# A change to a kernel

A Trainium2 kernel in raw Bass. Each change is traced through the code before it is run; then its result is given, and at the end why.

## The inputs

From the reference program:

~~~python
kernel_name = 'mk_decoder_preln_d2_seqx_r8_51af06'
~~~

The reference program's inputs, by name, type and shape:

~~~text
x: float32 [32, 128, 128]
ctx_1024: float32 [32, 128, 128]
itok_S_0_31: int32 [128]
L0_attn_W_DQ: float32 [64, 8]
L0_attn_W_UQ: float32 [8, 64]
L0_attn_W_DKV: float32 [128, 8]
L0_attn_W_UKV: float32 [16, 128]
L0_attn_W_QR: float32 [64, 8]
L0_attn_W_KR: float32 [64, 8]
L0_attn_W_O: float32 [8, 8]
L0_attn_q_norm_w: float32 [8]
L0_attn_k_norm_w: float32 [8]
L0_xattn_Wq: float32 [128, 128]
L0_xattn_Wkv: float32 [128, 16]
L0_xattn_Wc: float32 [128, 128]
L0_ffn_wf: float32 [128, 128]
L0_ffn_uf: float32 [128, 128]
L0_ffn_bf: float32 [128]
L0_ffn_wi: float32 [128, 128]
L0_ffn_ui: float32 [128, 128]
L0_ffn_bi: float32 [128]
L0_ffn_wc: float32 [128, 128]
L0_ffn_uc: float32 [128, 128]
L0_ffn_bc: float32 [128]
L0_ffn_wo: float32 [128, 128]
L0_ffn_uo: float32 [128, 128]
L0_ffn_bo: float32 [128]
L0_ffn_in_c: float32 [128]
L1_attn_Wq: float32 [128, 128]
L1_attn_bq: float32 [128]
L1_attn_Wk: float32 [128, 128]
L1_attn_bk: float32 [128]
L1_attn_Wv: float32 [128, 128]
L1_attn_bv: float32 [128]
L1_attn_Wp: float32 [128, 128]
L1_attn_bp: float32 [128]
L1_attn_Wo: float32 [128, 128]
L1_attn_bo: float32 [128]
L1_attn_u: float32 [1, 16, 1, 8]
L1_attn_v: float32 [1, 16, 1, 8]
L1_ffn_w_gate: float32 [16, 128]
L1_ffn_w1_e: float32 [16, 64, 128]
L1_ffn_w3_e: float32 [16, 64, 128]
L1_ffn_w2_e: float32 [16, 128, 64]
L1_ffn_w1_s: float32 [128, 128]
L1_ffn_w3_s: float32 [128, 128]
L1_ffn_w2_s: float32 [128, 128]
~~~

## The kernel

This version passes the check below. Parts that the changes do not touch are left out, as marked.

~~~python
from contextlib import ExitStack
import concourse.bass as bass
from concourse import mybir
F32 = mybir.dt.float32
BF16 = mybir.dt.bfloat16
I32 = mybir.dt.int32
ALU = mybir.AluOpType
ACT = mybir.ActivationFunctionType
AX = mybir.AxisListType
NB, S, D = 32, 128, 128
H, HD = 16, 8
R, PT = 4, 4
GW = 32
# ... lines 14 to 17 left out
STACK, USED = 64, 48
# ... lines 19 to 23 left out
C_ID, C_CAUSAL, C_HEAD, C_REP, C_SIN = 0, 128, 256, 272, 400
C_TIE_G, C_TIE_E, C_PARTS = 528, 544, 800
C_END = 802
EX, FW = 16, 64
TILES = EX * FW // 128 + 1
class Phase:
    pass
def wait(eng, sem, count):
    if isinstance(count, int) and count <= 0:
        return
    eng.wait_ge(sem, count)
def at(i, n=1):
    return bass.ds(i, n)
MANY = 99
def body_pairs(eng, body, tail=1):
# ... lines 39 to 46 left out
def body_quads(eng, body, tail=1):
# ... lines 48 to 64 left out
def decoder(nc, t, out):
    with ExitStack() as ctx:
        def sb(name, shape, dt=F32):
            return ctx.enter_context(nc.sbuf_tensor(name, shape, dt))
        def sems(prefix, names):
            return [ctx.enter_context(nc.semaphore(f"{prefix}_{n}")) for n in names.split()]
        X = sb("X", [S, NB, D])
        consts = sb("consts", [128, C_END])
        ident = consts[:, C_ID:C_ID + 128]
        identb = sb("identb", [128, 128], BF16)
        causal4 = sb("causal4", [128, PT, 128], BF16)
        psum = ctx.enter_context(nc.psum_tensor("psum", [128, 8, 512], F32))
        bank = [psum[:, i, :] for i in range(8)]
# ... lines 78 to 82 left out
        rstd = sb("rstd", [S, 1])
        minus_half = sb("minus_half", [S, 32])
        xn = sb("xn", [S, 1, D])
        xnT = sb("xnT", [D, S])
        squares = sb("squares", [S, 2 * H, HD])
# ... lines 88 to 115 left out
        wblk = sb("wblk", [128, 4, H, HD])
# ... lines 117 to 120 left out
        KEYS = 192
        ctxT = sb("ctxT", [D, NB, S])
# ... lines 123 to 126 left out
        BOTH = 128
        one_rows = sb("one_rows", [128, 1])
        k3T = sb("k3T", [128, 2, 2 * BOTH])
        key_top = sb("key_top", [128, KEYS], BF16)
        key_rest = sb("key_rest", [128, KEYS])
        kstack = sb("kstack", [128, 4, KEYS], BF16)
        v8 = sb("v8", [S, 4, 3, GW])
        wx = sb("wx", [D, 4, D])
# ... lines 135 to 148 left out
        seqT = sb("seqT", [D, NB, S])
# ... lines 150 to 158 left out
        pos_rows = sb("pos_rows", [S, 2, H, S + 1])
        pos_score = sb("pos_score", [S, 2, H, S])
# ... lines 161 to 163 left out
        stats4 = sb("stats4", [S, 4, 6])
        meanvar4 = sb("meanvar4", [S, 2, 4, 2])
        vareps4 = sb("vareps4", [S, NB])
# ... lines 167 to 173 stand in the diff
        projected = yT[:, 0:16, :].rearrange("s (a w) (h d) -> s a w h d", a=4, h=H)
        causalT4 = yT[:, 16:18, :].rearrange("s a k -> s (a k)").bitcast(BF16).rearrange("s (p k) -> s p k", p=PT)
        keysT = seqT[:, 0:16, :].rearrange("k a s -> k (a s)").bitcast(BF16).rearrange("k (a t s) -> k a t s", a=4, t=H // 2)
        shiftedT = seqT[:, 16:24, :].rearrange("k a s -> k (a s)").bitcast(BF16).rearrange("k (a t s) -> k a t s", a=2, t=H // 2)
        w_gate = sb("w_gate", [D, EX])
        w_up1 = sb("w_up1", [D, TILES, 128])
        w_up3 = sb("w_up3", [D, TILES, 128])
        w_down = sb("w_down", [128, TILES, D])
        spread = probs[0:3 * EX, :, :, :].rearrange("e a p k -> e (a p) k")
        spreadb = sb("spreadb", [128, TILES - 1, 128], BF16)
# ... lines 184 to 193 left out
        scores_space = pos_score[:, :, :, :].rearrange("s a h k -> s (a h k)")
# ... lines 195 to 202 left out
        rows_space = pos_rows[:, :, :, :].rearrange("s a h k -> s (a h k)")
# ... lines 204 to 206 left out
        ld = Phase()
        [ld.x, ld.w, ld.c, ld.b, ld.g, ld.d, ld.e, ld.f] = sems("ld", "x w c b g d e f")
        k0 = Phase()
        [k0.zero, k0.ones, k0.half, k0.kvzero, k0.wqx, k0.cast, k0.qnws, k0.qkw, k0.fold, k0.carry, k0.mask] = sems(
            "k0", "zero ones half kvzero wqx cast qnws qkw fold carry mask")
        A = Phase()
        [A.proj, A.sq, A.ms, A.mse, A.rr, A.qn, A.qtop, A.kn1, A.kn2, A.kn, A.ktop, A.split, A.hs, A.v,
         A.qT_ps, A.qT, A.kT_ps, A.kT, A.s, A.mx, A.nm, A.again_ps, A.again, A.s2, A.p, A.o, A.on,
         A.x] = sems(
            "a", "proj sq ms mse rr qn qtop kn1 kn2 kn ktop split hs v qT_ps qT kT_ps kT s mx nm again_ps again s2 p o "
            "on x")
        norm = sems("norm", "stats aggr var rstd xn xnT_ps xnT")
# ... lines 219 to 222 left out
        way_back = sems("back", "oT oT_ps rec")
# ... lines 224 to 227 left out
        A.weights, A.out_free, A.attn_free = A.p, A.on, A.x
        A.max_bank, A.score_bank, A.out_bank = bank[0:2], bank[2:4], bank[4]
        A.ln_bank, A.proj_bank, A.head_bank, A.key_bank = bank[5], bank[5], bank[6], bank[7]
        A.again_bank = A.head_bank
        A.shared_v, A.stacked = None, True
        B = Phase()
        [B.proj, B.q, B.kv, B.split, B.ks, B.vT_ps, B.v, B.qT_ps, B.qT, B.s, B.mx, B.nm, B.again_ps, B.again,
         B.s2, B.s2b, B.p, B.pb, B.o, B.on, B.aT_ps, B.aT, B.y, B.x] = sems(
# ... lines 236 to 239 left out
        B.attn_free = B.aT_ps
        B.max_space = psum[:, 0:2, 0:2 * KEYS].rearrange("s b (h k) -> s b h k", h=2)
        B.score_bank, B.sum_bank, B.out_bank, B.ln_bank, B.head_bank = bank[2:4], bank[4], bank[5], bank[6], bank[7]
        B.attn_space, B.y_space = B.head_bank[:, 0:S], B.head_bank[:, S:S + D]
        B.stacked = True
        probs_sum = probs
        C = Phase()
        [C.g, C.g2, C.f, C.c, C.keep, C.fresh, C.cell, C.zero_cell, C.scaled, C.padded, C.z, C.h, C.hT_ps, C.x] = sems(
            "c", "g g2 f c keep fresh cell zero_cell scaled padded z h hT_ps x")
        share_norm(C, 2 * NB)
        C.ln_bank = bank[2]
        STEP_GROUPS = NB // 4
        C.two_bank, C.third_bank = bank[0:2], bank[3:5]
        C.h_bank, C.hT_bank = bank[0:2], bank[3:5]
        P = Phase()
        [P.proj, P.q, P.split, P.v, P.bias, P.qT_ps, P.qT, P.kT_ps, P.kT,
         P.e, P.es, P.s, P.add, P.less, P.p, P.pT_ps, P.o, P.on, P.aT_ps, P.aT,
         P.y, P.x, P.bqs, P.zeroed, P.pos, P.shift, P.padded, P.parts] = sems(
            "d", "proj q split v bias qT_ps qT kT_ps kT e es s add less p pT_ps o "
            "on aT_ps aT y x bqs zeroed pos shift padded parts")
        P.skewed, P.placed = sems("d_skewed", "0 1 2 3"), sems("d_placed", "0 1 2 3")
# ... lines 261 to 266 left out
        P.weights, P.out_free, P.attn_free = P.p, P.on, P.aT_ps
        P.score_bank = quads[0:2]
        P.prob_bank, P.out_bank, P.ln_bank, P.pos_bank, P.head_bank = bank[2:4], bank[4], bank[5], bank[6], bank[7]
# ... lines 270 to 284 stand in the diff
            wait(dve, q.aggr, prev)
            for k in range(4):
                last = dve.bn_stats(stats4[:, k, :], X[:, at(4 * g + k), :])
            last.then_inc(q.stats, 1)
        def ln_group_second(dve, q, g, par):
            prev = g + q.base
            wait(dve, q.stats, prev + 1)
            wait(dve, q.xn, prev - 1)
            wait(dve, q.var, prev)
            dve.memset(carrier[0:1, :], 0.0)
            for k in range(4):
                last = dve.bn_aggr(meanvar4[:, par, k, :], stats4[:, k, :])
            last.then_inc(q.aggr, 1)
            wait(dve, q.aggr, prev + 1)
            wait(dve, q.rstd, prev - 1)
            dve.tensor_scalar(vareps4[:, at(4 * g, 4)].unsqueeze(2), meanvar4[:, par, :, 1:2], LN_EPS, None, ALU.add).then_inc(q.var, 1)
        def ln_group_stats(dve, q, g, par):
            ln_group_first(dve, q, g)
            ln_group_second(dve, q, g, par)
        def ln_group_rstd(pool, q, g):
            wait(pool, q.var, q.base + g + 1)
            wait(pool, q.xn, q.base + g - 1)
            pool.tensor_tensor(out=rstd4[:, at(4 * g, 4)], in0=vareps4[:, at(4 * g, 4)], in1=minus_half[:, 0:4], op=ALU.pow).then_inc(q.rstd, 1)
        def ln_group_apply(dve, q, g, par):
            wait(dve, q.rstd, q.base + g + 1)
            wait(dve, q.xnT_ps, q.base + g)
            for k in range(4):
# ... lines 312 to 342 stand in the diff
            for k in range(4):
                last = pe.transpose(q.ln_bank[:, k * S:(k + 1) * S], xn4[:, k, :], ident)
            last.then_inc(q.xnT_ps, 1)
        F = Phase()
        [F.cast, F.gate, F.scores, F.route, F.ties, F.split, F.cT_ps, F.cT, F.h1, F.h3, F.silu, F.gated, F.a,
         F.y, F.x, F.spread, F.zeroed] = sems(
            "f", "cast gate scores route ties split cT_ps cT h1 h3 silu gated a y x spread zeroed")
        share_norm(F, 3 * NB + NB // 2)
        F.h1_bank, F.h3_bank = bank[0:2], bank[2:4]
        F.combine_bank, F.y_bank, F.ln_bank, F.gate_bank = bank[4], bank[5], bank[6], bank[7]
# ... lines 353 to 357 left out
        [done.out] = sems("done", "out")
        block = ctx.enter_context(nc.Block())
        def ln_stats(dve, q, b, prev):
            prev = prev + q.base
            wait(dve, q.aggr, prev)
            dve.bn_stats(stats[:, :], X[:, at(b), :]).then_inc(q.stats, 1)
            wait(dve, q.stats, prev + 1)
            wait(dve, q.xn, prev)
# ... lines 366 to 369 left out
            wait(dve, q.rstd, prev)
            dve.tensor_scalar(vareps[:, :], meanvar[:, 1:2], LN_EPS, None, ALU.add).then_inc(q.var, 1)
        def turn_xn(pe, q, n, free, free_count):
            wait(pe, q.xn, q.base + n + 1)
            wait(pe, free, free_count)
            pe.transpose(q.ln_bank[:, 0:S], xn[:, 0, :], ident).then_inc(q.xnT_ps, 1)
        def save_xnT(act, q, n, dst, free, free_count):
            wait(act, q.xnT_ps, q.base + n + 1)
            wait(act, free, free_count)
            act.activation(dst, q.ln_bank[:, 0:S], ACT.Copy).then_inc(q.xnT, 1)
        def split_heads(pool, which, slots, sem, count, begin):
            src, stack = staged[:, which, :, :], stacks[:, which, :, :].rearrange("s h (t d) -> s h t d", d=HD)
            def part(i):
                first, n, step = slots[i]
# ... lines 384 to 387 left out
            pool.sem_inc(k0.carry, 1)
            pool.tensor_copy(part(0), spread_out(src, 0)).then_inc(sem, 1)
            wait(pool, sem, count + 1)
            pool.tensor_tensor(out=rest[:, :, :], in0=src, in1=part(0)[:, :, 0, :], op=ALU.subtract).then_inc(sem, 1)
            wait(pool, sem, count + 2)
            pool.sem_inc(k0.carry, 1)
            pool.tensor_copy(part(1), spread_out(rest[:, :, :], 1)).then_inc(sem, 1)
            wait(pool, sem, count + 3)
            pool.tensor_tensor(out=part(2)[:, :, 0, :], in0=rest[:, :, :], in1=part(1)[:, :, 0, :], op=ALU.subtract).then_inc(sem, 1)
        def part_slots(which, slots, i):
            first, n, step = slots[i]
            return stacks[:, which, :, :].rearrange("s h (t d) -> s h t d", d=HD)[:, :, first:first + (n - 1) * step + 1:step, :]
        def first_part(act, which, slots, src, sem):
            n = slots[0][1]
            act.activation(part_slots(which, slots, 0), src.unsqueeze(2).broadcast_to([S, H, n, HD]), ACT.Copy).then_inc(sem, 1)
        def other_parts(dve, which, slots, sem, count):
            wait(dve, sem, count)
            dve.tensor_tensor(rest[:, :, :], staged[:, which, :, :], part_slots(which, slots, 0)[:, :, 0, :], ALU.subtract).then_inc(sem, 1)
# ... lines 406 to 411 left out
        def turn_stack(pe, q, which, sem, to=None):
# ... lines 413 to 416 left out
        def save_stack(act, q, ps, sem, dst, n, free=None, free_count=0):
# ... lines 418 to 487 left out
        def save_outT(act, q, n):
            wait(act, q.o, (n + 1) * R)
            wait(act, q.oT_ps, q.first + n)
            act.activation(outT[:, :, :].rearrange("k r s -> k (r s)"), q.out_bank, ACT.Copy).then_inc(q.oT, 1)
        def turn_out(pe, q, n):
            wait(pe, q.oT, q.first + n + 1)
# ... lines 494 to 496 left out
        def normalise(dve, q, n, denominators=None):
            turned = q.out_bank.rearrange("s (h k) -> s h k", h=H)
            wait(dve, q.oT_ps, q.first + n + 1)
# ... lines 500 to 502 left out
            wait(dve, q.rec, q.first + n + 1)
# ... lines 504 to 521 left out
        def _(sp):
            sp.dma_start(consts[:, :], t["consts"]).then_inc(ld.c, 16)
            for dst, src in [(w_dq, t["L0_attn_W_DQ"]), (w_uqT, t["L0_attn_W_UQ"]),
# ... lines 525 to 529 left out
                sp.dma_start(dst[:, :], src).then_inc(ld.w, 16)
            for dst, src in [(w_qx[:, :], t["L0_xattn_Wq"]), (w_cx[:, :], t["L0_xattn_Wc"])]:
                sp.dma_start(dst, src).then_inc(ld.b, 16)
            sp.dma_start(w_kv[:, :], t["L0_xattn_Wkv"]).then_inc(ld.b, 16)
            sp.dma_start(ctxT[:, :, :], t["ctx_1024"]).then_inc(ld.b, 16)
            for i, name in enumerate(["wf", "wi", "wc", "wo"]):
                sp.dma_start(wx[:, i, :], t["L0_ffn_" + name]).then_inc(ld.g, 16)
            for i, name in enumerate(["uf", "ui", "uc", "uo"]):
                sp.dma_start(uc[:, i, :], t["L0_ffn_" + name]).then_inc(ld.g, 16)
            for i, name in enumerate(["bf", "bi", "bc", "bo"]):
                sp.dma_start(gate_bias[:, i:i + 1], t["L0_ffn_" + name].rearrange("(m a) -> m a", a=1)).then_inc(ld.g, 16)
            for i, name in enumerate(["bf", "bi", "bc"]):
                sp.dma_start(bias3[:, i, :], t["L0_ffn_" + name].partition_broadcast(3)).then_inc(ld.g, 16)
            sp.dma_start(cell0[:, :], t["L0_ffn_in_c"].rearrange("(m a) -> m a", a=1)).then_inc(ld.g, 16)
            for i, name in enumerate(["Wq", "Wk", "Wv"]):
                sp.dma_start(wqkv[:, i, :], t["L1_attn_" + name]).then_inc(ld.d, 16)
            sp.dma_start(w_p[:, :], t["L1_attn_Wp"]).then_inc(ld.d, 16)
            sp.dma_start(w_o1[:, :], t["L1_attn_Wo"]).then_inc(ld.d, 16)
            for i, name in enumerate(["bq", "u", "v", "bk", "bv", "bp", "bo"]):
                row = t["L1_attn_" + name]
                if len(row.shape) > 1:
# ... lines 551 to 556 stand in the diff
                sp.sem_inc(k0.carry, 1)
                wait(sp, P.placed[r], 16 * (n - 1))
                sp.sem_inc(k0.carry, 1)
                sp.dma_start(skew[par][heads].rearrange("h (i c) -> i h c", i=S), pos_rows[:, par, heads, :]).then_inc(P.skewed[r], 16)
            def read_shifted(n, par, r):
                heads = slice(r * PT, (r + 1) * PT)
                wait(sp, P.skewed[r], 16 * (n + 1))
                sp.sem_inc(k0.carry, 1)
                wait(sp, P.placed[r], 16 * n)
                sp.sem_inc(k0.carry, 1)
                wait(sp, P.add, (n - 2) * R + r + 1)
                sp.sem_inc(k0.carry, 1)
                sp.dma_start(pos_score[:, par, heads, :], skew[par][heads, S:S * (S + 1)].rearrange("h (i j) -> i h j", i=S))\
# ... lines 570 to 580 left out
                read_shifted(n, par, 0)
                write_rows(n, par, 3)
                read_shifted(n, par, 1)
# ... lines 584 to 599 stand in the diff
                             y_chunk[i % 4]).then_inc(E.written[i % 4], 16)
# ... lines 601 to 607 stand in the diff
                sp.dma_start(out[4 * g:4 * g + 4].rearrange("b s d -> s b d"), X[:, 4 * g:4 * g + 4, :]).then_inc(done.out, 16)
            sp.wait_ge(done.out, 16 * NG)
        @block.gpsimd
        def _(pool):
            pool.dma_start(X[:, :, :], t["x"].rearrange("b s d -> s b d")).then_inc(ld.x, 16)
# ... lines 613 to 620 left out
            pool.memset(v8[:, :, :, :], 0.0).then_inc(k0.kvzero, 1)
            pool.wait_ge(k0.kvzero, 2)
            pool.memset(v8[:, :, 0, HD:HD + 1], 1.0).then_inc(k0.kvzero, 1)
            for half in range(2):
                pool.wait_ge(k0.kvzero, 3 + half)
                pool.memset(v8[half * STACK:(half + 1) * STACK, :, 1 + half, HD:HD + 1], 1.0).then_inc(k0.kvzero, 1)
            pool.wait_ge(k0.kvzero, 5)
            pool.memset(pos_rows[:, :, :, 0:1], 0.0).then_inc(P.zeroed, 1)
# ... lines 629 to 638 left out
            def place_v(n, par, four):
                wait(pool, A.hs, n + 1)
                wait(pool, A.o, (n - 1) * R)
                pool.sem_inc(k0.carry, 1)
# ... lines 643 to 672 left out
            def cross_attention():
# ... lines 674 to 682 left out
                def query_parts(n, par):
# ... lines 684 to 693 left out
                    pool.tensor_tensor(out=part_slots(par, LEFT_SLOTS, 2)[:, :, 0, :], in0=rest[:, :, :],
                                       in1=part_slots(par, LEFT_SLOTS, 1)[:, :, 0, :], op=ALU.subtract).then_inc(B.split, 1)
# ... lines 696 to 723 left out
            def relative_attention():
                def output_bias(n):
                    wait(pool, P.xn, P.base + n + 1)
                    pool.tensor_tensor(out=X[:, at(n), :], in0=X[:, at(n), :], in1=bias_rows[:, 6:7, :], op=ALU.add)\
# ... lines 728 to 743 left out
                pool.wait_ge(ld.d, LOADS_D)
# ... lines 745 to 751 left out
                        split(n, K)
                ln_rstd(pool, P, 3)
                output_bias(3)
# ... lines 755 to 771 stand in the diff
                lower_e = consts[:, C_TIE_E:C_TIE_E + EX * EX].rearrange("s (a e f) -> s a e f", a=1, e=EX)\
                    .broadcast_to(by_expert)
                def ties(g):
# ... lines 775 to 784 left out
                with pool.Fori(1, NG - 1) as g:
# ... lines 786 to 790 left out
        def _(dve):
            dve.wait_ge(ld.c, 16)
            dve.wait_ge(ld.w, LOADS)
            dve.tensor_copy(identb[:, :], ident).then_inc(k0.cast, 1)
            dve.tensor_copy(causal4[:, :, :], consts[:, C_CAUSAL:C_CAUSAL + S].unsqueeze(1).broadcast_to([S, PT, S])).then_inc(k0.cast, 1)
# ... lines 796 to 801 left out
            dve.tensor_copy(avT[:, :], bank[0][0:HD, 0:HD]).then_inc(k0.fold, 1)
            dve.wait_ge(k0.fold, 3)
            dve.tensor_copy(small[:, 0:2, :], bank[1][0:HD, 0:2 * HD].rearrange("e (w d) -> e w d", w=2)).then_inc(k0.fold, 1)
            dve.tensor_tensor(small[:, 2, :], bank[1][0:HD, 2 * HD:3 * HD], qnws[0:HD, :], ALU.mult).then_inc(k0.fold, 1)
            dve.tensor_copy(small[:, 3, :], bank[1][0:HD, 3 * HD:4 * HD]).then_inc(k0.fold, 1)
# ... lines 807 to 812 left out
            def rms_sum(n):
                wait(dve, A.sq, n + 1)
                wait(dve, A.mse, n)
                dve.tensor_reduce(ms[:, :], squares[:, :, :], AX.X, ALU.add).then_inc(A.ms, 1)
# ... lines 817 to 844 left out
            def largest(n, par, r):
# ... lines 846 to 848 left out
                first = head(r, 0)
# ... lines 850 to 992 left out
            def recurrence():
# ... lines 994 to 1069 left out
                dve.tensor_reduce(ms[:, 0:H], kn1[:, :, :], AX.X, ALU.add).then_inc(P.shift, 1)
# ... lines 1071 to 1078 left out
                for i in range(3):
                    dve.wait_ge(P.shift, 2 * (i + 1))
                    dve.tensor_copy(stacks[:, K, :, USED + i:USED + i + 1], ms[:, 0:H].unsqueeze(2)).then_inc(P.shift, 1)
                    if i < 2:
                        dve.wait_ge(P.shift, 2 * i + 3)
                        dve.tensor_tensor(ms[:, 0:H].unsqueeze(2), ms[:, 0:H].unsqueeze(2),
                                          stacks[:, K, :, USED + i:USED + i + 1], ALU.subtract).then_inc(P.shift, 1)
# ... lines 1086 to 1096 left out
                def residual_h(g, par):
                    wait(dve, C.hT_ps, g + 1)
                    dve.tensor_tensor(X[:, at(4 * g, 4), :], X[:, at(4 * g, 4), :],
# ... lines 1100 to 1102 left out
            def relative_attention():
# ... lines 1104 to 1110 left out
                def add_max(n, par, r):
# ... lines 1112 to 1115 left out
                    dve.sem_inc(k0.carry, 1)
                    for p in range(PT):
                        last = dve.tensor_tensor_reduce(summed[:, r % 2, p, :], P.score_bank[r % 2][:, p, :], pos_score[:, par, r * PT + p, :],
                                                        1.0, -3.0e38, ALU.add, ALU.max, topmost[:, r % 2, p:p + 1])
                    last.then_inc(P.add, 1)
                def take_max(n, r):
                    wait(dve, P.add, n * R + r + 1)
                    dve.tensor_tensor(summed[:, r % 2, :, :], summed[:, r % 2, :, :],
                                      topmost[:, r % 2, :].unsqueeze(2).broadcast_to([S, PT, S]), ALU.subtract).then_inc(P.less, 1)
                def body(b, par, left):
                    later = not isinstance(b, int) or b > 0
# ... lines 1127 to 1132 stand in the diff
                    take_max(b, 2)
                    add_max(b, par, 3)
                    take_max(b, 3)
                    if left >= 1:
# ... lines 1137 to 1142 stand in the diff
                        ln_apply(dve, P, b + 4, b + 4)
                residual_h(0, 0)
                residual_h(1, 1)
# ... lines 1146 to 1164 left out
            relative_attention()
            def position_weights():
                dve.wait_ge(ld.e, 16)
# ... lines 1168 to 1188 stand in the diff
                def step(g, k, emit):
                    wait(dve, F.route, g * ROUTE_STEPS + k)
                    emit().then_inc(F.route, 1)
# ... lines 1192 to 1305 left out
        def _(act):
# ... lines 1307 to 1381 left out
            def cross_attention():
# ... lines 1383 to 1394 left out
                def save_v(n, four):
# ... lines 1396 to 1398 left out
                    for half in range(2):
                        rows = slice(half * STACK, (half + 1) * STACK)
# ... lines 1401 to 1457 left out
            def recurrence():
# ... lines 1459 to 1465 left out
                def save_group(g):
                    wait(act, C.xnT_ps, C.base + g + 1)
                    act.activation(seqT[:, at(4 * g, 4), :], C.ln_bank.rearrange("d (b s) -> d b s", b=4), ACT.Copy).then_inc(C.xnT, 1)
# ... lines 1469 to 1491 left out
            def relative_attention():
                def save_rows(n, par, r):
                    wait(act, P.e, n * R + r + 1)
                    wait(act, P.skewed[r], 16 * (n - 1))
                    act.activation(pos_rows[:, par, r * PT:(r + 1) * PT, 1:S + 1],
                                   P.pos_bank.rearrange("s (p k) -> s p k", p=PT), ACT.Copy).then_inc(P.es, 1)
                def stage(n, four):
                    wait(act, P.proj, n + 1)
                    wait(act, P.split, splits(n, Q))
                    act.activation(staged[:, Q:K + 1, :, :].rearrange("s w h d -> s (w h d)"), P.ln_bank[:, 128:384], ACT.Copy).then_inc(P.q, 1)
                    wait(act, P.o, (n - 3) * R)
                    act.activation(values[:, four, :, 0:HD], P.ln_bank[:, 384:512].rearrange("s (h d) -> s h d", h=H), ACT.Copy)\
# ... lines 1504 to 1512 left out
                def body(b, four, left):
                    par = four % 2
                    later = not isinstance(b, int) or b > 0
# ... lines 1516 to 1521 stand in the diff
                        save_xnT(act, P, b + 3, xnT[:, :], P.proj, b + 3)
                    if left >= 2:
                        save_qT(b + 2, (four + 2) % 4)
# ... lines 1525 to 1529 left out
                    exps_turned(b, 2)
                    if left >= 2:
                        save_rows(b + 2, par, 1)
# ... lines 1533 to 1538 stand in the diff
                act.wait_ge(P.zeroed, 1)
                act.wait_ge(P.pos, 3)
                act.activation(posT[:, :, :].rearrange("k t s -> k (t s)"), P.head_bank.bitcast(BF16), ACT.Copy).then_inc(P.pos, 1)
                squash(0, 0)
                squash(1, 1)
                save_xnT(act, P, 0, xnT[:, :], P.proj, 0)
# ... lines 1545 to 1551 left out
                save_xnT(act, P, 1, xnT[:, :], P.proj, 1)
# ... lines 1553 to 1563 left out
                save_xnT(act, P, 2, xnT[:, :], P.proj, 2)
                save_rows(0, 0, 3)
                stage(2, 2)
                save_qT(1, 1)
                save_kT(1, 1)
                for r in range(R - 1):
# ... lines 1570 to 1594 stand in the diff
                    wait(act, F.xnT_ps, F.base + g + 1)
                    act.activation(xT[:, gpar, :, :].rearrange("d b s -> d (b s)"), F.ln_bank, ACT.Copy).then_inc(F.xnT, 1)
                def gate(g):
# ... lines 1598 to 1601 left out
                def save_combine(g, gpar):
                    wait(act, F.cT_ps, g + 1)
                    act.activation(combineT[:, gpar, :, :].rearrange("e b s -> e (b s)"), F.gate_bank, ACT.Copy)\
                       .then_inc(F.cT, 1)
                def tile(g, gpar, k):
                    n, par = g * TILES + k, (gpar + k) % 2
# ... lines 1608 to 1610 left out
                def body(g, par, left):
                    for k in range(TILES):
# ... lines 1613 to 1625 left out
        def _(pe):
            pe.wait_ge(ld.c, 16)
            pe.wait_ge(ld.w, LOADS)
            pe.matmul(bank[0][0:HD, 0:HD], w_ukvT[:, HD:2 * HD], w_dkv[:, :], start=True, stop=True).then_inc(k0.fold, 1)
# ... lines 1630 to 1632 left out
            pe.wait_ge(k0.cast, 2)
            pe.transpose(A.key_bank.bitcast(BF16)[:, 0:S], causal4[:, 0, :], identb[:, :]).then_inc(k0.mask, 1)
            pe.wait_ge(k0.fold, 2)
            pe.matmul(bank[1][0:HD, 3 * HD:4 * HD], avT[:, :], w_oT[:, :], start=True, stop=True).then_inc(k0.fold, 1)
# ... lines 1637 to 1639 left out
            def project(n):
                wait(pe, A.xnT, n + 1)
# ... lines 1642 to 1747 left out
            def cross_attention():
# ... lines 1749 to 1777 left out
                def score(n, par, four, r):
# ... lines 1779 to 1782 left out
                    for p in range(PT):
                        half = p % 2
                        rows = slice(half * STACK, half * STACK + USED)
# ... lines 1786 to 1788 left out
                def moving(par, r):
                    half, first = (r % 2) * STACK, head(r, 0) // 2
# ... lines 1791 to 1798 left out
                def score_sums(n, par, four, j):
                    wait(pe, B.pb, 2 * n + j)
                    pe.sem_inc(k0.carry, 1)
                    for half in range(2):
                        rows = slice(half * STACK, (half + 1) * STACK)
# ... lines 1804 to 1940 left out
            def relative_attention():
# ... lines 1942 to 1988 left out
                def turn_less(n, r):
                    wait(pe, P.less, n * R + r + 1)
                    wait(pe, P.p, n * R + r - 1)
                    for p in range(PT):
                        last = pe.transpose(P.prob_bank[r % 2][:, p * S:(p + 1) * S], summed[:, r % 2, p, :], ident)
                    last.then_inc(P.pT_ps, 1)
                def body(b, four, left):
# ... lines 1996 to 2009 left out
                        project(b + 3)
                    turn_less(b, 1)
                    if left >= 2:
# ... lines 2013 to 2018 stand in the diff
                    if left >= 2:
                        score_beside_position(b + 1, after, 0, b + 2, on, 1)
                    elif left >= 1:
                        score(b + 1, after, 0)
                    if later:
# ... lines 2024 to 2029 stand in the diff
                        output(pe, P, b - 1, w_o1[:, :])
                    if left >= 2:
                        score_beside_position(b + 1, after, 1, b + 2, on, 2)
# ... lines 2033 to 2036 left out
                pe.wait_ge(ld.d, LOADS_D)
# ... lines 2038 to 2070 left out
                for r in range(R - 1):
                    position_score(1, 1, r)
                pe.wait_ge(C.x, NB // 4)
                score(0, 0, 0)
# ... lines 2075 to 2092 stand in the diff
                        last = pe.matmul(E.y_bank[i % 2][a * NB:(a + 1) * NB, c * D:(c + 1) * D], seqT[:, :, 16 * chunk + j],
# ... lines 2094 to 2099 stand in the diff
            def experts():
                def gate(g, gpar):
                    wait(pe, F.xnT, F.base + g + 1)
                    wait(pe, F.cT, g)
                    for k in range(4):
                        last = pe.matmul(F.gate_bank[:, k * EX:(k + 1) * EX], xT[:, gpar, k, :], w_gate[:, :], start=True, stop=True)
# ... lines 2106 to 2111 left out
                def first_up(g, gpar, k):
                    n, par = g * TILES + k, (gpar + k) % 2
                    x = xT[:, gpar, :, :].rearrange("d b s -> d (b s)")
                    wait(pe, F.silu, n - 1)
                    pe.matmul(F.h1_bank[par], w_up1[:, k, :], x, start=True, stop=True).then_inc(F.h1, 1)
                def second_up(g, gpar, k):
                    n, par = g * TILES + k, (gpar + k) % 2
                    x = xT[:, gpar, :, :].rearrange("d b s -> d (b s)")
                    wait(pe, F.gated, n - 1)
                    pe.matmul(F.h3_bank[par], w_up3[:, k, :], x, start=True, stop=True).then_inc(F.h3, 1)
                def spread_weights(g, gpar, k):
                    if k == 0:
                        wait(pe, F.cT, g + 1)
                    wait(pe, F.a, g * (TILES - 1) + k)
                    pe.matmul(F.combine_bank, spreadb[:, k, :], combineT[:, gpar, :, :].rearrange("e b s -> e (b s)"),
                              start=True, stop=True).then_inc(F.spread, 1)
                def down(g, gpar, k):
# ... lines 2129 to 2131 left out
                    if k < TILES - 1:
                        wait(pe, F.a, g * (TILES - 1) + k + 1)
# ... lines 2134 to 2160 left out
                pe.wait_ge(ld.f, LOADS_F)
# ... lines 2162 to 2217 left out
~~~

## The check

Each version is built for the chip and then run in the instruction-level simulator with its race detector on. The run must end, and the outputs must be finite and agree with the reference within bounds. A version can fail by a data race, a semaphore race, a deadlock, NaN or inf, wrong values, a read of memory that it has not written, or a refusal by the build. The simulator fills memory that was never written with NaN and refuses most reads of bytes that still belong to an earlier tile.

## Change 1, to the kernel above

~~~diff
--- before.py
+++ after.py
@@ -167,7 +167,6 @@
         rstd4 = sb("rstd4", [S, NB])
         xn4 = sb("xn4", [S, 4, D])
         itok = sb("itok", [1, S], I32)
-        gathered = pos_score[:, :, :, :]
         yT = sb("yT", [D, NB, S])
         y_chunk = [hidden[:, 0, :, :], hidden[:, 1, :, :]] + [
             qT[:, i, :, :].rearrange("k t s -> k (t s)").bitcast(F32).rearrange("k (c o) -> k c o", c=4) for i in range(2)]
@@ -270,15 +269,16 @@
         P.shared_v, P.stacked = None, True
         P.attn_space, P.y_space = P.ln_bank[:, 128:128 + S], P.ln_bank[:, 256:256 + D]
         E = Phase()
-        [E.by_pool, E.by_dve, E.by_act, E.mm, E.ev, E.x] = sems("e", "by_pool by_dve by_act mm ev x")
+        [E.early, E.late5, E.late6, E.late7, E.mm, E.ev, E.x] = sems("e", "early late5 late6 late7 mm ev x")
         E.written = P.skewed
         E.back = P.placed
         CHUNKS = 8
         ORDER = [0, 1, 2, 3, 4, 5, 6, 7]
-        BACK = [0, 1, 2, 4, NB // 4]
+        BACK = [(4, 5), (5, 6), (6, 8), (0, 4)]
         y_rows = nc.dram_tensor("y_rows", (S, NB, D), F32, kind="Internal").ap()
         share_norm(E, 3 * NB + NB // 4)
-        E.ln_bank = bank[5]
+        E.ln_banks = [P.head_bank, P.pos_bank]
+        E.xn_spaces = [xn4, wx]
         E.y_bank = bank[0:2]
         def ln_group_first(dve, q, g):
             prev = g + q.base
@@ -312,31 +312,51 @@
                 last = dve.tensor_scalar(xn4[:, k:k + 1, :], X[:, at(4 * g + k), :], meanvar4[:, par, k, 0:1], rstd4[:, at(4 * g + k)],
                                          ALU.subtract, ALU.mult)
             last.then_inc(q.xn, 1)
-        EARLY = {"pool": (0, 8), "dve": (8, 0), "act": (8, 8)}
-        LATER = {"pool": (0, 6), "dve": (6, 5), "act": (11, 5)}
-        def gathered_by(who, chunk):
-            if chunk in (2, 3):
-                return (0, 16) if who == "pool" else (16, 0)
-            return (EARLY if chunk < 2 else LATER)[who]
-        def gathered_until(who, chunk):
-            order = {"pool": [2, 3, 0, 1, 4, 5, 6, 7]}.get(who, [0, 1, 4, 5, 6, 7])
-            if chunk not in order:
-                return 0
-            return sum(gathered_by(who, i)[1] for i in order[:order.index(chunk) + 1])
+        def in_group_slots(g):
+            return (g + NB // 8) % (NB // 4)
+        EARLY_CHUNKS = 5
+        dead_rows = [wblk[:, :, :, :].rearrange("s a h d -> s (a h d)"), k3T[:, :, :].rearrange("s a k -> s (a k)"),
+                     kstack[:, :, :].rearrange("s a k -> s (a k)").bitcast(F32), v8[:, :, :, :].rearrange("s a b g -> s (a b g)"),
+                     squares[:, :, :].rearrange("s h d -> s (h d)")]
+        dead_places = [rows[:, i * D:(i + 1) * D] for rows, n in zip(dead_rows, (4, 4, 3, 3, 2)) for i in range(n)]
+        late_rows = pos_rows[:, :, :, :].rearrange("s a h k -> s (a h k)")
         def matrix(chunk, j):
-            if chunk in (2, 3):
+            if chunk < 2:
+                return ctxT[:, 16 * chunk + j, :]
+            if chunk < 4:
                 return yT[:, 16 * (chunk - 2) + j, :]
-            return gathered[:, chunk % 2, j, :]
-        def gather_one(eng, copy, chunk, j, sem):
-            layer = eng.value_load(itok[0:1, 16 * chunk + j:16 * chunk + j + 1], min_val=0, max_val=NB - 1)
-            copy(matrix(chunk, j), ctxT[:, at(layer), :].rearrange("d a o -> d (a o)")).then_inc(sem, 1)
-        def gather_chunk(eng, copy, who, chunk, sem):
-            if chunk >= 4:
-                eng.wait_ge(E.mm, 1 + chunk % 2 if chunk < 6 else chunk - 1)
-                eng.sem_inc(k0.carry, 1)
-            first, count = gathered_by(who, chunk)
-            for j in range(first, first + count):
-                gather_one(eng, copy, chunk, j, sem)
+            if chunk == 4:
+                return dead_places[j]
+            if chunk < 7:
+                first = (16 * (chunk - 5) + j) * D
+                return late_rows[:, first:first + D]
+            return pos_score[:, 0, j, :]
+        def chosen_layer(eng, chunk, j):
+            return eng.value_load(itok[0:1, 16 * chunk + j:16 * chunk + j + 1], min_val=0, max_val=NB - 1)
+        def fetch(eng, chunk, j, layer, sem):
+            eng.dma_start(matrix(chunk, j), t["ctx_1024"][:, at(layer), :].rearrange("d a o -> d (a o)")).then_inc(sem, 16)
+        def stats_in_tail(dve, g):
+            wait(dve, P.x, 4 * g + 4)
+            ln_group_stats(dve, E, g, g % 2)
+        def apply_in_tail(eng, g):
+            wait(eng, E.rstd, E.base + g + 1)
+            wait(eng, E.xnT_ps, E.base + g - 1)
+            for k in range(4):
+                last = eng.tensor_scalar(E.xn_spaces[g % 2][:, k:k + 1, :], X[:, 4 * g + k:4 * g + k + 1, :], meanvar4[:, g % 2, k, 0:1],
+                                         rstd4[:, 4 * g + k:4 * g + k + 1], ALU.subtract, ALU.mult)
+            last.then_inc(E.xn, 1)
+        def turn_in_tail(pe, g):
+            wait(pe, E.xn, E.base + g + 1)
+            wait(pe, E.xnT, E.base + g - 1)
+            for k in range(4):
+                last = pe.transpose(E.ln_banks[g % 2][:, k * S:(k + 1) * S], E.xn_spaces[g % 2][:, k, :], ident)
+            last.then_inc(E.xnT_ps, 1)
+        def save_in_tail(act, g):
+            slot = in_group_slots(g)
+            wait(act, E.xnT_ps, E.base + g + 1)
+            if g >= NB // 8:
+                wait(act, P.s, (NB - 3 + g - NB // 8) * R)
+            act.activation(seqT[:, 4 * slot:4 * slot + 4, :], E.ln_banks[g % 2].rearrange("d (b s) -> d b s", b=4), ACT.Copy).then_inc(E.xnT, 1)
         def turn_group(pe, q, n):
             wait(pe, q.xn, q.base + n + 1)
             wait(pe, q.xnT, q.base + n)
@@ -551,6 +571,25 @@
                     row = row.rearrange("a h b p -> (a h b p)")
                 sp.dma_start(bias_rows[:, i, :], row.partition_broadcast(S)).then_inc(ld.d, 16)
             sp.dma_start(itok[0:1, :], t["itok_S_0_31"].rearrange("(a s) -> a s", a=1)).then_inc(ld.e, 16)
+            sp.dma_start(w_gate[:, :], t["L1_ffn_w_gate"]).then_inc(ld.f, 16)
+            for dst, name in [(w_up1, "w1"), (w_up3, "w3")]:
+                sp.dma_start(dst[:, 0:TILES - 1, :].rearrange("h t m -> h (t m)"),
+                             t[f"L1_ffn_{name}_e"].rearrange("h e f -> h (e f)")).then_inc(ld.f, 16)
+                sp.dma_start(dst[:, TILES - 1, :], t[f"L1_ffn_{name}_s"]).then_inc(ld.f, 16)
+            pairs = t["L1_ffn_w2_e"].rearrange("f (t p) h -> p f t h", p=2)
+            for p in range(2):
+                sp.dma_start(w_down[p * FW:(p + 1) * FW, 0:TILES - 1, :], pairs[p]).then_inc(ld.f, 16)
+            sp.dma_start(w_down[:, TILES - 1, :], t["L1_ffn_w2_s"]).then_inc(ld.f, 16)
+            sp.wait_ge(ld.e, 16)
+            sp.wait_ge(A.x, NB)
+            for chunk in (2, 3):
+                for j in range(16):
+                    fetch(sp, chunk, j, chosen_layer(sp, chunk, j), E.early)
+            sp.wait_ge(B.x, NB)
+            for chunk in (4, 0, 1):
+                for j in range(16):
+                    fetch(sp, chunk, j, chosen_layer(sp, chunk, j), E.early)
+            sp.dma_start(spread[:, :, :], t["spread"].rearrange("k (t m) -> k t m", t=TILES - 1)).then_inc(ld.f, 16)
             def write_rows(n, par, r):
                 heads = slice(r * PT, (r + 1) * PT)
                 wait(sp, P.es, n * R + r + 1)
@@ -584,16 +623,12 @@
             body_quads(sp, shift_positions)
             read_shifted(NB - 1, 1, 2)
             read_shifted(NB - 1, 1, 3)
-            sp.dma_start(w_gate[:, :], t["L1_ffn_w_gate"]).then_inc(ld.f, 16)
-            for dst, name in [(w_up1, "w1"), (w_up3, "w3")]:
-                sp.dma_start(dst[:, 0:TILES - 1, :].rearrange("h t m -> h (t m)"),
-                             t[f"L1_ffn_{name}_e"].rearrange("h e f -> h (e f)")).then_inc(ld.f, 16)
-                sp.dma_start(dst[:, TILES - 1, :], t[f"L1_ffn_{name}_s"]).then_inc(ld.f, 16)
-            pairs = t["L1_ffn_w2_e"].rearrange("f (t p) h -> p f t h", p=2)
-            for p in range(2):
-                sp.dma_start(w_down[p * FW:(p + 1) * FW, 0:TILES - 1, :], pairs[p]).then_inc(ld.f, 16)
-            sp.dma_start(w_down[:, TILES - 1, :], t["L1_ffn_w2_s"]).then_inc(ld.f, 16)
-            sp.dma_start(spread[:, :, :], t["spread"].rearrange("k (t m) -> k t m", t=TILES - 1)).then_inc(ld.f, 16)
+            late = {5: E.late5, 6: E.late6, 7: E.late7}
+            for chunk in (5, 6, 7):
+                if chunk == 7:
+                    sp.wait_ge(P.add, (NB - 1) * R)
+                for j in range(16):
+                    fetch(sp, chunk, j, chosen_layer(sp, chunk, j), late[chunk])
             for i, chunk in enumerate(ORDER):
                 sp.wait_ge(E.ev, i + 1)
                 sp.dma_start(y_rows[16 * chunk:16 * chunk + 16].rearrange("(c a) b o -> (a b) c o", a=4),
@@ -601,7 +636,7 @@
             for written in E.written:
                 sp.wait_ge(written, 16 * (NB + CHUNKS // 4))
             for i in range(4):
-                first, last = BACK[i], BACK[i + 1]
+                first, last = BACK[i]
                 sp.dma_start(yT[:, 4 * first:4 * last, :], y_rows[:, 4 * first:4 * last, :]).then_inc(E.back[i], 16)
             for g in range(NG):
                 sp.wait_ge(F.x, g + 1)
@@ -755,17 +790,10 @@
                 body_pairs(pool, body, tail=2)
             relative_attention()
             def position_weights():
-                pool.wait_ge(ld.e, 16)
-                pool.wait_ge(B.x, NB)
-                for chunk in (2, 3):
-                    gather_chunk(pool, pool.tensor_copy, "pool", chunk, E.by_pool)
-                pool.wait_ge(P.x, NB)
                 for g in range(NB // 4):
                     ln_group_rstd(pool, E, g)
-                    for j in (2 * g, 2 * g + 1):
-                        gather_one(pool, pool.tensor_copy, j // 8, j % 8, E.by_pool)
-                for chunk in (4, 5, 6, 7):
-                    gather_chunk(pool, pool.tensor_copy, "pool", chunk, E.by_pool)
+                    if g < NB // 4 - 1:
+                        apply_in_tail(pool, g)
             position_weights()
             def experts():
                 by_expert = [S, 4, EX, EX]
@@ -1127,6 +1155,14 @@
                     take_max(b, 1)
                     if left >= 4:
                         ln_stats(dve, P, b + 4, b + 4)
+                    if left == 3:
+                        stats_in_tail(dve, 0)
+                    if left == 2:
+                        stats_in_tail(dve, 1)
+                    if left == 1:
+                        stats_in_tail(dve, 2)
+                    if left == 0:
+                        stats_in_tail(dve, 5)
                     if later:
                         normalise(dve, P, b - 1)
                     add_max(b, par, 2)
@@ -1137,6 +1173,11 @@
                         add_max(b + 1, 1 - par, 0)
                         take_max(b + 1, 0)
                         add_max(b + 1, 1 - par, 1)
+                    if left == 1:
+                        stats_in_tail(dve, 3)
+                        stats_in_tail(dve, 4)
+                    if left == 0:
+                        stats_in_tail(dve, 6)
                     if later:
                         residual_y(dve, P, b - 1)
                     if left >= 4:
@@ -1168,21 +1209,12 @@
                 dve.wait_ge(ld.f, LOADS_F)
                 dve.wait_ge(F.zeroed, 2)
                 dve.tensor_copy(spreadb[0:3 * EX, :, :], spread[:, :, :]).then_inc(F.cast, 1)
-                dve.wait_ge(P.x, NB)
-                ln_group_stats(dve, E, 0, 0)
-                with dve.Fori(0, NB // 8 - 1) as pair:
-                    ln_group_stats(dve, E, 2 * pair + 1, 1)
-                    ln_group_apply(dve, E, 2 * pair, 0)
-                    ln_group_stats(dve, E, 2 * pair + 2, 0)
-                    ln_group_apply(dve, E, 2 * pair + 1, 1)
-                ln_group_stats(dve, E, NB // 4 - 1, 1)
-                ln_group_apply(dve, E, NB // 4 - 2, 0)
-                ln_group_apply(dve, E, NB // 4 - 1, 1)
-                for chunk in (4, 5, 6, 7):
-                    gather_chunk(dve, dve.tensor_copy, "dve", chunk, E.by_dve)
+                stats_in_tail(dve, NB // 4 - 1)
+                apply_in_tail(dve, NB // 4 - 1)
                 def add_rows(g):
+                    slot = in_group_slots(g)
                     dve.wait_ge(E.back[[0, 1, 2, 2, 3, 3, 3, 3][g]], 16 * (NB + 1))
-                    dve.tensor_tensor(X[:, 4 * g:4 * g + 4, :], X[:, 4 * g:4 * g + 4, :], yT[:, 4 * g:4 * g + 4, :], ALU.add).then_inc(E.x, 1)
+                    dve.tensor_tensor(X[:, 4 * g:4 * g + 4, :], X[:, 4 * g:4 * g + 4, :], yT[:, 4 * slot:4 * slot + 4, :], ALU.add).then_inc(E.x, 1)
                 return add_rows
             add_rows = position_weights()
             def experts():
@@ -1516,6 +1548,8 @@
                     if later:
                         save_outT(act, P, b - 1)
                     exps_turned(b, 0)
+                    if left == 0:
+                        save_in_tail(act, 1)
                     if left >= 1:
                         save_rows(b + 1, 1 - par, 3)
                     if left >= 3:
@@ -1533,6 +1567,10 @@
                     if later:
                         save_attnT(act, P, b - 1)
                     exps_turned(b, 3)
+                    if left == 1:
+                        save_in_tail(act, 0)
+                    if left == 0:
+                        save_in_tail(act, 2)
                     if left >= 2:
                         save_kT(b + 2, par)
                         save_rows(b + 2, par, 2)
@@ -1570,25 +1608,18 @@
                     save_rows(1, 1, r)
                 body_quads(act, body, tail=1)
                 save_outT(act, P, NB - 1)
+                save_in_tail(act, 3)
                 save_attnT(act, P, NB - 1)
             relative_attention()
             def position_weights():
-                act.wait_ge(P.x, NB)
-                act.wait_ge(ld.e, 16)
-                act.wait_ge(F.cast, 1)
-                for g in range(NB // 4):
-                    wait(act, E.xnT_ps, E.base + g + 1)
-                    act.activation(seqT[:, 4 * g:4 * g + 4, :], E.ln_bank.rearrange("d (b s) -> d b s", b=4), ACT.Copy).then_inc(E.xnT, 1)
-                    for j in (2 * g, 2 * g + 1):
-                        gather_one(act, act.copy, j // 8, 8 + j % 8, E.by_act)
+                for g in range(4, NB // 4):
+                    save_in_tail(act, g)
                 def save_y(i):
                     wait(act, E.mm, i + 1)
                     wait(act, E.written[i % 4], 16 * (NB + i // 4))
                     act.activation(y_chunk[i % 4].rearrange("b c o -> b (c o)"), E.y_bank[i % 2], ACT.Copy).then_inc(E.ev, 1)
                 for i in range(CHUNKS):
                     save_y(i)
-                    if 0 <= i < 4:
-                        gather_chunk(act, act.copy, "act", i + 4, E.by_act)
             position_weights()
             def experts():
                 def save_group(g, gpar):
@@ -2013,6 +2044,10 @@
                         score_beside_position(b, four, 3, b + 2, on, 0)
                     else:
                         score(b, four, 3)
+                    if left == 1:
+                        turn_in_tail(pe, 0)
+                    if left == 0:
+                        turn_in_tail(pe, 1)
                     turn_less(b, 2)
                     weigh_values(pe, P, b, four, 0)
                     weigh_values(pe, P, b, four, 1)
@@ -2024,6 +2059,8 @@
                         wait(pe, P.v, b + 4 if left >= 3 else NB)
                         turn_attn(pe, P, b - 1)
                     turn_less(b, 3)
+                    if left == 0:
+                        turn_in_tail(pe, 2)
                     if left >= 2:
                         turn_k(b + 2)
                     if later:
@@ -2075,18 +2112,18 @@
                 score(0, 0, 1)
                 body_quads(pe, body, tail=1)
                 turn_out(pe, P, NB - 1)
+                turn_in_tail(pe, 3)
                 turn_attn(pe, P, NB - 1)
                 output(pe, P, NB - 1, w_o1[:, :])
             relative_attention()
             def position_weights():
-                pe.wait_ge(P.x, NB)
-                turn_group(pe, E, 0)
-                with pe.Fori(1, NB // 4) as g:
-                    turn_group(pe, E, g)
+                for g in range(4, NB // 4):
+                    turn_in_tail(pe, g)
                 def multiply(i, chunk):
-                    wait(pe, E.by_pool, gathered_until("pool", chunk))
-                    wait(pe, E.by_dve, gathered_until("dve", chunk))
-                    wait(pe, E.by_act, gathered_until("act", chunk))
+                    if chunk < EARLY_CHUNKS:
+                        wait(pe, E.early, 16 * 16 * EARLY_CHUNKS)
+                    else:
+                        wait(pe, [E.late5, E.late6, E.late7][chunk - EARLY_CHUNKS], 16 * 16)
                     wait(pe, E.ev, i - 1)
                     for j in range(16):
                         a, c = j % 4, j // 4
@@ -2094,6 +2131,7 @@
                                          matrix(chunk, j), start=True, stop=True)
                     last.then_inc(E.mm, 1)
                 pe.wait_ge(E.xnT, E.base + NB // 4)
+                pe.wait_ge(P.x, NB)
                 for i, chunk in enumerate(ORDER):
                     multiply(i, chunk)
             position_weights()
~~~

### Trace

1. Diff in order.
- `gathered` goes. E semaphores become `early late5 late6 late7 mm ev x`. `BACK` becomes slot ranges. E turns into banks 7 and 6 and normalises into `xn4` and `wx`.
- The on-chip gather from `ctxT` becomes DMAs from DRAM into `ctxT`, `yT`, dead buffers, `pos_rows` and `pos_score[:, 0]`.
- sp: the `ld.f` loads and chunks 2, 3, 4, 0, 1 move up; chunks 5, 6, 7 come after the last `read_shifted`.
- pool: rstd plus apply for groups 0..6. dve: stats in bodies 28..31, apply for group 7. act and pe: saves and turns in bodies 30 and 31. `add_rows` is remapped.

2. Slots. `in_group_slots(g)` is (g+4)%8, so groups 0..3 go to slots 4..7 and groups 4..7 to slots 0..3. The matmul reads `seqT[:, :, token]`, so `y_rows` is in slot order. `BACK` transfers 0..3 bring slots 4, 5, 6–7, 0–3. `add_rows` waits on [0,1,2,2,3,3,3,3] and reads `4 * slot`. Groups 2 and 3 read slots 6 and 7 from transfer 2. The permutation is consistent.

3. Does a save destroy planes of `keysT` still in use? `keysT` has four planes of 1024 bf16 = 512 fp32 = 4 rows, so plane a is slot a. Group 4 waits `P.s` >= 29*4 = 116, and sequence 28 is the last on plane 0. Groups 5, 6, 7 wait 120, 124, 128. Slots 4 and 5 are the two `shiftedT` planes. The last position score of 30 comes before act's `save_rows(30, 0, 3)` in body 29, and that of 31 before `save_rows(31, 1, 3)` in body 30. Saves 0 and 1 come in act's bodies 30 and 31, after those `P.e` waits. Any alias of rows 24..31 is in left-out lines.

4. Destination sizes. Dead places: wblk 512, k3T 512, kstack 768 bf16 = 384 fp32, v8 384, squares 256; 4+4+3+3+2 = 16 rows. `pos_rows` has 2*16*129 = 4128 elements and chunks 5 and 6 use 4096. Chunk 7 needs 16 head rows and has them. All are fp32 rows on 128 partitions.

5. Are the late destinations free? Before chunk 5, sp has waited `P.skewed[r]` >= 16*32 for every r through `read_shifted(31, ...)`; all row-writing DMAs have read `pos_rows`. Act's writes precede them by `P.es`. Chunk 7 waits `P.add` >= 124, so all adds of sequence 30, the last user of parity 0, are complete. Sequence 31 uses parity 1.

6. Are the early destinations free? `ctxT` was intact until the old gather, its only printed reader, and `B.x` >= 32 comes first (B's own reads are in left-out lines); the source is now DRAM. `yT` for chunks 2 and 3 now waits only for `A.x` >= 32, where pool had waited for `B.x`. Its aliases are `projected` and `causalT4`; whether B reads either is in left-out lines. The dead buffers look like A and B storage; any users in C and P would be in left-out lines.

7. `spread` overlays `probs` and now loads after B. Does P write `probs`? In the passing order this load followed `read_shifted(31, 1, 3)`, whose `P.add` wait is only 29*4+4 = 120, so attention of 30 and 31 could still run. A P use of `probs` for those would already have raced. The number of `ld.f` loads is unchanged.

8. DMA counts. `E.early` gets 5*16 DMAs of 16 = 1280, and pe waits for 1280, the full total. Each late semaphore gets 256 and is waited at 256. The Trainium skill's DMA page warns against partial counts when DMAs share a semaphore; only full totals are used here. `itok` is guarded by `ld.e` >= 16.

9. Norm counts, base 104. dve stats g waits `xn` >= 103+g, so apply g-2 has released `meanvar4[:, g%2]`. Pool apply g waits `xnT_ps` >= 103+g, so turn g-2 has released its space. Turn g waits `xnT` >= 103+g, so save g-2 has released its bank. `wx` was last needed by C.

10. Can dve's `xn` increment for group 7 overtake pool's for group 6? dve waits `rstd` >= 112, posted by pool's rstd(7), queued behind apply(6). The skill's PSUM page gives GpSimd a strict FIFO, and the GPSIMD page says each core reaches N+1 only after its share of N; completion of all eight on rstd(7) therefore includes apply(6). Ordered.

11. Banks. Turn(1) writes bank 6 in body 31. `turn_less(31, 1)` has waited `P.p` >= 124, i.e. exps (30,3), which act runs after `save_rows(31, 1, 3)`: the bank has been read. Turn(0) writes bank 7 in body 30, whose last reader is act's `save_kT(31)` in body 29. `turn_less(30, 1)` waits only `P.p` >= 120, exps (29,3), just before that save, so this alone does not close it. Act then runs `save_rows(31, par, 2)`. Position score (31,3) must reuse the single `pos_bank` after that save, and the pattern of `score_beside_position` puts it earlier in pe's body 30; that line is left out.

12. Cycles. stats(2) in body 30 needs apply(0), needing only stats(0) from body 28 and pool out of its attention loop. stats(4) needs apply(2), which needs turn(0), before `turn_less(30, 2)`. stats(5) needs apply(3), which needs turn(1); pe reaches it with score (31,3), whose bank was released by `add_max(31, 1)` in dve's body 30, and `take_max(31, 1)` precedes stats(5). stats(6) needs apply(4), which needs turn(2) after `turn_less(31, 3)`, fed by the earlier `take_max(31, 3)`. Act's save(1) needs turn(1), which needs exps only up to (30,3). Save(3) follows `save_outT(31)`, which releases `turn_out(31)` and turn(3). No cycle, given no late wait in pool's hidden body.

13. Removed waits. Act's `P.x` wait is covered by `E.mm`, since pe now waits `P.x` >= 32 before multiplying into banks 0 and 1. Act's `F.cast` wait is covered because dve casts before apply(7), whose `xn` leads to turn(7) and save(7). stats(7) waits `P.x` >= 32. pe's writes into bank 1 still wait for `ev`.

14. Legality. Pool's `tensor_scalar` has SBUF operands and two fp32 pointer scalars; no PSUM is involved. The fetches are plain fp32 HWDGE copies with contiguous 512-byte rows.

15. No printed line breaks the change. The riskiest access is turn(0) into bank 7, closed by act's order through the `pos_bank` release, followed by the earlier writes of `yT` and the dead buffers, whose users are partly hidden. The forecast is a pass; a data race would be the likeliest failure.

Verdict before the run: it passes the check (chance of passing: 77 in 100).

### Result

The version passed the check. It also gave the right result on a Trainium2 chip.

## Why change 1 passed

A near version failed with a data race:

~~~text
RaceCondition: Single-core race (core 0)
READ(X) without proper synchronization with prior op WRITE(X) which is DVE instruction #3162, but this READ is only synchronized with DVE instructions through #3161.
Prior Instruction I-6707 : DVE TensorTensor wait:S[d_y]>=32 out=[dt.float32@X_set+3968:[[4096, 128], [1, 128]]] in=[dt.float32@X_set+3968:[[4096, 128], [1, 128]], dt.float32@psum_set+2816:[[4096, 128], [1, 128]]] op=AluOpType.add  update:S[d_x]++1
Current Instruction I-6716 : DVE BNStats out=[dt.float32@stats4_set+18:[[24, 128], [1, 6]]] in=[dt.float32@X_set+3968:[[4096, 128], [1, 128]]]  update:S[norm_stats]++1
~~~

From that version to this one:

~~~diff
--- before.py
+++ after.py
@@ -336,4 +336,7 @@
         def fetch(eng, chunk, j, layer, sem):
             eng.dma_start(matrix(chunk, j), t["ctx_1024"][:, at(layer), :].rearrange("d a o -> d (a o)")).then_inc(sem, 16)
+        def stats_in_tail(dve, g):
+            wait(dve, P.x, 4 * g + 4)
+            ln_group_stats(dve, E, g, g % 2)
         def apply_in_tail(eng, g):
             wait(eng, E.rstd, E.base + g + 1)
@@ -1154,11 +1157,11 @@
                         ln_stats(dve, P, b + 4, b + 4)
                     if left == 3:
-                        ln_group_stats(dve, E, 0, 0)
+                        stats_in_tail(dve, 0)
                     if left == 2:
-                        ln_group_stats(dve, E, 1, 1)
+                        stats_in_tail(dve, 1)
                     if left == 1:
-                        ln_group_stats(dve, E, 2, 0)
+                        stats_in_tail(dve, 2)
                     if left == 0:
-                        ln_group_stats(dve, E, 5, 1)
+                        stats_in_tail(dve, 5)
                     if later:
                         normalise(dve, P, b - 1)
@@ -1172,8 +1175,8 @@
                         add_max(b + 1, 1 - par, 1)
                     if left == 1:
-                        ln_group_stats(dve, E, 3, 1)
-                        ln_group_stats(dve, E, 4, 0)
+                        stats_in_tail(dve, 3)
+                        stats_in_tail(dve, 4)
                     if left == 0:
-                        ln_group_stats(dve, E, 6, 0)
+                        stats_in_tail(dve, 6)
                     if later:
                         residual_y(dve, P, b - 1)
@@ -1207,5 +1210,5 @@
                 dve.wait_ge(F.zeroed, 2)
                 dve.tensor_copy(spreadb[0:3 * EX, :, :], spread[:, :, :]).then_inc(F.cast, 1)
-                ln_group_stats(dve, E, NB // 4 - 1, 1)
+                stats_in_tail(dve, NB // 4 - 1)
                 apply_in_tail(dve, NB // 4 - 1)
                 def add_rows(g):
~~~

The tightest place is group 7's statistics. The message names the pair. `X_set+3968` is 31*128, sequence 31, written by `residual_y` (`wait:S[d_y]>=32`, incrementing `d_x`). `stats4_set+18` is k=3 at six values each, so the reader is the last `bn_stats` of group 7. Both run on DVE. In the near version, `ln_group_stats(dve, E, NB // 4 - 1, 1)` waits only on norm semaphores before that read, and none of them proves the last residual add complete.

`stats_in_tail` puts `wait(dve, P.x, 4 * g + 4)` first. For g=7 this is `P.x` >= 32, which only the 32nd increment, the add's own, can satisfy. The removed block had the same guard as `dve.wait_ge(P.x, NB)`.

The deciding rule is that issue order on one engine does not make a write visible to the next read. The message applies it, and the Trainium skill's VectorE page states it: DRAIN does not make a same-engine read-after-write safe.

For groups 0 to 6 the thresholds are 4 to 28. By body 31, before `residual_y(dve, P, b - 1)`, 30 adds have been issued, so no wait can block forever. The passing version also gave the right result on the chip.

The trace in hindsight. The forecast was right. Step 13 holds the decisive fact, "stats(7) waits `P.x` >= 32", but gives it one clause and never names the sequence 31 add it orders. Step 15 put the chief risk on turn(0) in bank 7 instead.
Step 13 is false in "pe's writes into bank 1 still wait for `ev`": for i=1 the count is i-1 = 0, so `wait` returns at once. Only i=3, 5 and 7 wait, for 2, 4 and 6; the first write comes after `P.x` >= 32.
Steps 3, 6, 7, 11 and 12 rest partly on left-out lines: aliases, early `yT` and dead-buffer users, `probs`, the position-score order and pool's body. The pass shows no race or cycle there in the simulator.

To carry over. When a norm's statistics move directly behind the residual adds on the same VectorE queue, check that a wait that proves the last add complete, such as one on the add's own completion count, or an explicit drain covers the last row read, since queue order does not and waits on the norm's other semaphores need not.
